# A change to a kernel

A Trainium2 kernel in raw Bass. Each change is traced through the code before it is run; then its result is given, and at the end why.

## The inputs

The reference program's inputs, by name, type and shape:

~~~text
x: float32 [8, 128, 512]
ctx_4096: float32 [8, 128, 512]
pos_BxS2: int32 [8, 128]
mask_BxSxS2_ik0: int32 [8, 128, 128]
g_xattn: float32 [1]
g_ffn: float32 [1]
L0_xattn_Wq: float32 [512, 4096]
L0_xattn_Wk: float32 [512, 1024]
L0_xattn_Wv: float32 [512, 1024]
L0_xattn_Wo: float32 [4096, 512]
L0_ffn_w12: float32 [1024, 512]
L0_ffn_b12: float32 [1024]
L0_ffn_w3: float32 [512, 512]
L0_ffn_b3: float32 [512]
~~~

## The kernel

This version passes the check below. Parts that the changes do not touch are left out, as marked.

~~~python
import concourse.bass as bass
import numpy as np
from concourse import mybir
from contextlib import ExitStack
F32 = mybir.dt.float32
F32R = mybir.dt.float32r
I32 = mybir.dt.int32
ALU = mybir.AluOpType
ACT = mybir.ActivationFunctionType
B, S, E = 8, 128, 512
H, KVH, D = 32, 8, 128
GH = H // KVH
KT = E // 128
TOK = B * S
HB = B // 2
HT = HB * S
MAX_POS, THETA = 512, 10000.0
EPS = 1e-5
SCORE_SCALE = -1.0 / float(np.sqrt(np.float32(D)))
MASKED = float(2.0 ** 100)
HUGE = float(3.0e38)
NEWTON = 3
NEWTON_OPS = 2 + 3 * NEWTON
UNITS = 2 * KVH
PAIRS = 2 * UNITS
KBLOCKS = UNITS
QBLOCKS = 4 * UNITS
# ... lines 28 to 35 stand in the diff
         ("K", 5, 0), ("V", 12), ("K", 5, 1), ("Q", 0), ("K", 6, 0), ("Q", 1), ("K", 6, 1), ("Q", 2), ("Q", 3),
         ("K", 7, 0), ("V", 13), ("K", 7, 1), ("V", 14), ("V", 15), ("Q", 4)]
K_ORDER = [blk[1:] for blk in STAGE if blk[0] == "K"]
ROT_ORDER = [blk for blk in STAGE if blk[0] != "V"]
TILES_AT = {-1: [("ctx", 0), ("ctx", 1), ("ctx", 2), ("ctx", 3)], 1: [("rope", 0), ("rope", 1)],
            2: [("ctx", 4), ("ctx", 5), ("ctx", 6), ("ctx", 7)], 5: [("rope", 2), ("rope", 3)],
            17: [("x", 0), ("x", 1)], 18: [("x", 2), ("x", 3)], 21: [("x", 4), ("x", 5)], 22: [("x", 6), ("x", 7)]}
TILES = [t for i in sorted(TILES_AT) for t in TILES_AT[i]]
H_T = len(TILES)
FFN_TILES = 12
LATE = 3
WARM = 8
WK_CHUNK = [0, 1, 6, 8, 12, 16, 18, 19]
WV_CHUNK = [[2, 3, 4, 5], [7, 9, 10, 11]]
WQ_CHUNK = [13, 14, 15, 17]
V_CHUNKS = sorted([0, 1, 2] + WV_CHUNK[1])
SPLITS_AT = {7: [6], 8: [7], 9: [8, 9], 10: [10], 11: [11], 13: [12], 14: [13], 15: [14], 16: [15],
             17: [16], 18: [17], 21: [18], 25: [19], 35: [20, 21, 22, 23]}
LOADS_AT = {0: [8], 1: [9], 2: [10], 3: [11], 4: [12], 5: [13], 7: [14], 8: [15], 9: [16], 10: [17], 11: [18],
            12: [19], 14: [20], 15: [21], 16: [22], 17: [23], 18: [24], 19: [25], 22: [26], 26: [27]}
Q_FIRST = [5, 6, 7]
def rope_table():
    inv_freq = (1.0 / THETA ** (np.arange(0, D, 2, dtype=np.float32) / np.float32(D))).astype(np.float32)
    angle = np.arange(MAX_POS, dtype=np.float32)[:, None] * inv_freq[None, :]
    c, s = np.cos(angle), np.sin(angle)
    return np.ascontiguousarray(np.concatenate([c, c, s, -s], axis=1).astype(np.float32))
def build(nc, x, ctx, pos, mask, g_x, g_f, Wq, Wk, Wv, Wo, w12, b12, w3, b3, out):
    table = nc.inline_tensor(rope_table(), "rope_table")
    table = table.ap() if hasattr(table, "ap") else table
    k_dram = nc.dram_tensor("k_scratch", [UNITS * 128, HB * 2 * S], F32, kind="Internal").ap()
    s_dram = nc.dram_tensor("s_scratch", [4 * 128, GH * S], F32, kind="Internal").ap()
    p_dram = nc.dram_tensor("p_scratch", [4 * 128, GH * S], F32, kind="Internal").ap()
    v_dram = nc.dram_tensor("v_scratch", [2 * KVH * 2 * 128, HB * D], F32, kind="Internal").ap()
    es = ExitStack()
    base = (nc.sbuf_base + 31) // 32 * 32
    at = {"top": base}
    def place(name, shape, dt, offset=None):
        size = int(np.prod(shape[1:])) * 4
        if offset is None:
            offset = at["top"]
            at["top"] += (size + 31) // 32 * 32
        at[name] = offset
        return nc.alloc_sbuf_tensor_at(name, shape, dt, offset=offset)
    def sem(name):
        return es.enter_context(nc.semaphore(name))
    with es:
        xT_hi, xT_lo = place("xT_hi", [128, KT, TOK], F32R), place("xT_lo", [128, KT, TOK], F32R)
        cT_hi, cT_lo = place("cT_hi", [128, KT, TOK], F32R), place("cT_lo", [128, KT, TOK], F32R)
        resid = place("resid", [128, B, E], F32)
# ... lines 85 to 91 left out
        k_parts = place("k_parts", [128, 2, HB, 2 * S], F32R)
        v_hi, v_lo = place("v_hi", [128, 2, HB, D], F32R), place("v_lo", [128, 2, HB, D], F32R)
# ... lines 94 to 122 left out
        ks_parts = place("ks_parts", [128, 2, HB, 2 * S], F32R, at["o_hi"])
# ... lines 124 to 182 left out
        pe_score, dve_masked, dve_mask = sems("pe_score", "dve_masked", "dve_mask")
# ... lines 184 to 200 left out
        def u(n):
            return n // 16, n // 2 % 8, n % 2
        def on_pe(n):
            return n < HEAD_T or n >= 4 * UNITS - TAIL_T
        def turned(n):
            return ST0 <= n < ST1
        def apart(t):
            return t.rearrange("p (b j a) -> p b a j", b=HB, j=4)
        def together(t):
            return t.rearrange("p (b a j) -> p b a j", b=HB, j=4)
        def masked_turn(n):
            return n + 1 if n < ST0 else n + 1 - (ST1 - ST0)
        def turn_of(n):
            return n + 1 if n < HEAD_T else HEAD_T + n - (4 * UNITS - TAIL_T) + 1
# ... lines 215 to 328 left out
        def _(sp):
# ... lines 330 to 407 left out
            def store_p(gg, c, k):
                n = n_of(gg, c, k)
                slot = 2 * (c % 2) + k
                sp.wait_ge(dve_pblk, n + 1 - HEAD_T)
                sp.dma_start(p_dram[slot * 128:(slot + 1) * 128, :], p_blk[:, k, :]).then_inc(p_stored[k], 16)
            def load_p(gg, c, k):
                n = n_of(gg, c, k)
                slot = 2 * (c % 2) + k
                sp.wait_ge(p_stored[k], 16 * swap_turn(gg, c))
                if not (isinstance(n, int) and n < HEAD_T + 2):
                    sp.wait_ge(act_pThi, n - 1)
                    sp.wait_ge(pool_pTlo, n - 1 - HEAD_T)
                sp.dma_start(p32[:, k, :].rearrange("p (i x) -> p i x", i=4),
                             p_dram[slot * 128:(slot + 1) * 128, :].rearrange("(i c) (j x) -> (c j) i x", i=4, j=4)).then_inc(p_loaded[k], 16)
# ... lines 422 to 427 left out
            def store_s(n):
                k, slot = n % 2, n % 4
                sp.wait_ge(dve_sblk, n + 1 - ST0)
                sp.dma_start(s_dram[slot * 128:(slot + 1) * 128, :], s_blk[:, k, :]).then_inc(s_stored[k], 16)
            def load_s(n):
                k, slot, m = n % 2, n % 4, (n - ST0) // 2
                sp.wait_ge(s_stored[k], 16 * (m + 1))
                if m:
                    sp.wait_ge(dve_mask, n - 1)
                sp.dma_start(s32[:, k, :].rearrange("p (j x) -> p j x", j=4),
                             s_dram[slot * 128:(slot + 1) * 128, :].rearrange("(j b) (i x) -> (b i) j x", j=4, i=4)).then_inc(s_loaded[k], 16)
# ... lines 439 to 683 left out
            load_next_chunk(40)
            store_p(*u(41))
            next_v(1, 5)
            store_s(43)
            load_p(*u(41))
            load_next_chunk(41)
            load_s(43)
            store_p(*u(42))
            store_s(44)
            load_p(*u(42))
            next_k(0, 6)
            load_s(44)
            store_p(*u(43))
            store_s(45)
            load_next_chunk(42)
            load_p(*u(43))
            load_next_chunk(43)
            load_s(45)
            store_p(*u(44))
            store_s(46)
            load_s(46)
            load_next_chunk(44)
            load_p(*u(44))
            store_p(*u(45))
            store_s(47)
            load_next_chunk(45)
            load_p(*u(45))
            next_v(0, 6)
            load_s(47)
            store_p(*u(46))
            store_s(48)
            next_k(1, 6)
            load_p(*u(46))
            load_s(48)
            store_p(*u(47))
            store_s(49)
            load_p(*u(47))
            load_next_chunk(46)
            load_s(49)
            load_next_chunk(47)
            store_p(*u(48))
            store_s(50)
            load_s(50)
            load_p(*u(48))
            load_next_chunk(48)
            store_p(*u(49))
            store_s(51)
            load_s(51)
            load_p(*u(49))
# ... lines 733 to 747 stand in the diff
            next_k(1, KVH - 1)
            bias3_load()
            next_v(0, KVH - 1)
            ffn_load(5)
            ffn_load(6)
            ffn_load(7)
            ffn_load(8)
            ffn_load(9)
            bias_load(0)
            next_v(1, KVH - 1)
            ffn_load(10)
            ffn_load(11)
            bias_load(1)
            store_out(0)
            store_out(1)
            store_out(2)
            store_out(3)
            store_out(4)
            store_out(5)
            store_out(6)
            store_out(7)
            sp.wait_ge(out_stored, 16 * B)
        @block.tensor
        def _(pe):
            def three(dst, st, mv_, start, stop):
                nc.tensor.matmul(dst, st[0], mv_[0], start=start, stop=False)
                nc.tensor.matmul(dst, st[0], mv_[1], start=False, stop=False)
                return nc.tensor.matmul(dst, st[1], mv_[0], start=False, stop=stop)
            def transpose4(dst, src):
                for t in range(4):
                    mm = nc.tensor.transpose(dst[:, t * 128:(t + 1) * 128], src(t), ident[:, :])
                return mm
            def tiles_done(t):
                pe.wait_ge(act_tile, t + 1)
                pe.wait_ge(dve_tile, lo_count(t))
            def tile(what, b):
                t = tile_of(what, b)
                if t >= 4:
                    tiles_done(t - 4)
                if what == "ctx":
                    pe.wait_ge(ctx_loaded[b], 16)
                    mm = transpose4(tile_bank(t), lambda k: ctx_raw[:, b, k * 128:(k + 1) * 128])
                elif what == "x":
                    pe.wait_ge(act_xn, b + 1)
                    mm = transpose4(tile_bank(t), lambda k: xnorm[:, b % 4, k * 128:(k + 1) * 128])
                else:
                    pe.wait_ge(rope_loaded[2 * b], 16)
                    pe.wait_ge(rope_loaded[2 * b + 1], 16)
                    mm = transpose4(tile_bank(t), lambda k: rope_tok[:, 2 * b + k % 2, (k // 2) * 128:(k // 2 + 1) * 128])
                mm.then_inc(pe_tile, 1)
            def k_block(r, kk, part=None):
                group, half = K_ORDER[kk]
                s = WK_CHUNK[group]
# ... lines 801 to 825 left out
            def q_block(gg, e, r=None):
                bank = (e if r is None else r) % 2
                r = KBLOCKS + 16 * gg + e if r is None else r
                if isinstance(gg, int) and 16 * gg + e < 8:
                    s = WQ_CHUNK[e % 4]
                else:
                    s = 16 * gg + 16 + 8 * (e // 8) + e % 4
                pe.wait_ge(act_whi, s + 1)
                pe.wait_ge(pool_wlo, pool_split(s))
                pe.wait_ge(dve_rot, r - 1)
                hi, lo = wq_parts(e % 4)
                half = (e // 4) % 2
                tk = slice(half * HT, (half + 1) * HT)
                for k in range(KT):
                    w = slice(k * 128, (k + 1) * 128)
                    mm = three(f_bank[bank][:, :], (hi[:, w], lo[:, w]), (xT_hi[:, k, tk], xT_lo[:, k, tk]), k == 0, k == KT - 1)
                mm.then_inc(pe_kq, 1)
            def warm(n):
                for _ in range(n):
                    nc.tensor.transpose(pv_bank[:, 0:128], ident[:, :], ident[:, :])
            pe.wait_ge(ident_done, 1)
            warm(WARM)
            tile("ctx", 0)
            warm(6)
            tile("ctx", 1)
            tile("ctx", 2)
            tile("ctx", 3)
            warm(3)
            tiles_done(tile_of("ctx", 1))
            k_block(0, 0, 0)
            tiles_done(tile_of("ctx", 3))
            kk = vi = r = 0
            for i, blk in enumerate(STAGE[:-1]):
                if blk[0] == "K":
                    if kk == 2:
                        tiles_done(tile_of("ctx", 7))
                    k_block(r, kk, 1 if kk == 0 else None)
                    kk += 1
                elif blk[0] == "V":
                    v_block(vi)
                    vi += 1
                else:
                    if blk[1] == 0:
                        tiles_done(tile_of("x", 7))
                    q_block(0, blk[1], r)
                r += blk[0] != "V"
                for what, b in TILES_AT.get(i, []):
                    tile(what, b)
            def scores(gg, c, k):
                n = n_of(gg, c, k)
                half, b = (c // 2) % 2, 2 * (c % 2) + k
                pe.wait_ge(act_qhi, n + 1)
                pe.wait_ge(pool_qlo, n + 1)
                if k == 0:
                    pe.wait_ge(k_loaded[half], 16 * (2 * gg + c // 4 + 1))
                if turned(n):
                    if n == ST0:
                        pe.wait_ge(dve_mask, ST0)
                    else:
                        pe.wait_ge(dve_sblk, n - ST0)
                    three(s_banks[:, 0:512], (k_parts[:, half, b, 0:S], k_parts[:, half, b, S:2 * S]),
                          (q_hi[:, k].rearrange("p h s -> p (h s)"), q_lo[:, k].rearrange("p h s -> p (h s)")), True, True).then_inc(pe_score, 1)
# ... lines 888 to 894 stand in the diff
                    nc.tensor.matmul(s_banks[:, 256 * h:256 * (h + 1)], q_hi[:, k, h, :], k_parts[:, half, b, :], start=True, stop=False)
                    mm = nc.tensor.matmul(s_banks[:, 256 * h:256 * h + 128], q_lo[:, k, h, :], k_parts[:, half, b, 0:128], start=False, stop=True)
                mm.then_inc(pe_score, 1)
            def prob_transpose(gg, c, k):
                n = n_of(gg, c, k)
                pe.wait_ge(pool_norm, n + 1)
                if n == 0:
                    pe.wait_ge(dve_vlo, 16)
                elif n > 4 * UNITS - TAIL_T or n < HEAD_T:
                    pe.wait_ge(act_pThi, n)
                    pe.wait_ge(dve_pTlo, turn_of(n) - 1)
                transpose4(t_bank, lambda h: prob[:, k, h, :]).then_inc(pe_pT, 1)
            def pv(gg, c, k):
                n = n_of(gg, c, k)
                half, b = (c // 2) % 2, 2 * (c % 2) + k
                pe.wait_ge(act_pThi, n + 1)
                if on_pe(n):
                    pe.wait_ge(dve_pTlo, turn_of(n))
                else:
                    pe.wait_ge(pool_pTlo, n + 1 - HEAD_T)
                if b == 0:
                    pe.wait_ge(v_loaded[half], 32 * (2 * gg + c // 4 + 1))
                if not (isinstance(n, int) and n == 0):
                    pe.wait_ge(act_ohi, n)
                    pe.wait_ge(dve_olo, n)
                three(pv_bank[:, :], (v_hi[:, half, b, :], v_lo[:, half, b, :]),
                      (pT_hi[:, k].rearrange("p h s -> p (h s)"), pT_lo[:, k].rearrange("p h s -> p (h s)")), True, True).then_inc(pe_pv, 1)
            def out_proj(gg, c, k):
                n = n_of(gg, c, k)
                s = 16 * gg + 16 + 8 * (c // 4) + GH + 3
                pe.wait_ge(act_ohi, n + 1)
                pe.wait_ge(dve_olo, n + 1)
                pe.wait_ge(act_whi, s + 1)
                pe.wait_ge(pool_wlo, pool_split(s))
                bank = bank_of_out(gg, c, k)
                if bank is not o_bank[k]:
                    pe.wait_ge(dve_rot, ROTS - 1 + k)
                elif isinstance(gg, int) and 8 * gg + c == PAIRS - 1:
                    pe.wait_ge(dve_acc, n - 1)
                else:
                    pe.wait_ge(dve_acc, n + 1)
                for h in range(GH):
                    mm = three(bank[:, :], (o_hi[:, k, h, :], o_lo[:, k, h, :]), wo_parts((c // 4) % 2, h), h == 0, h == GH - 1)
                mm.then_inc(pe_out, 1)
            def h_tile(b):
                pe.wait_ge(act_xn, B + b + 1)
                if b < 2:
                    pe.wait_ge(dve_mask, 8 * KVH)
                elif b < 4:
                    tiles_done(H_T + b - 2)
                elif b == 4:
                    pe.wait_ge(act_pThi, 8 * KVH)
                    pe.wait_ge(dve_pTlo, HEAD_T + TAIL_T)
# ... lines 948 to 989 left out
            prob_transpose(0, 0, 0)
# ... lines 991 to 994 left out
            prob_transpose(0, 0, 1)
# ... lines 996 to 1135 left out
            out_proj(*u(34))
            scores(*u(39))
            pv(*u(35))
            q_block(0, 44)
            out_proj(*u(35))
            pv(*u(36))
            scores(*u(40))
            q_block(0, 45)
            out_proj(*u(36))
            scores(*u(41))
            pv(*u(37))
            q_block(0, 46)
            scores(*u(42))
            out_proj(*u(37))
            pv(*u(38))
            q_block(0, 47)
            out_proj(*u(38))
            pv(*u(39))
            scores(*u(43))
            q_block(0, 48)
            out_proj(*u(39))
            scores(*u(44))
            pv(*u(40))
            q_block(0, 49)
            out_proj(*u(40))
            scores(*u(45))
            pv(*u(41))
            q_block(0, 50)
            out_proj(*u(41))
            scores(*u(46))
            pv(*u(42))
            q_block(0, 51)
            out_proj(*u(42))
            pv(*u(43))
            scores(*u(47))
            q_block(0, 52)
            out_proj(*u(43))
            scores(*u(48))
            pv(*u(44))
            q_block(0, 53)
            out_proj(*u(44))
            pv(*u(45))
            scores(*u(49))
            q_block(0, 54)
            q_block(0, 55)
            pv(*u(46))
            scores(*u(50))
            out_proj(*u(45))
            pv(*u(47))
# ... lines 1185 to 1218 stand in the diff
            q_block(0, 63)
            pv(3, 3, 1)
            prob_transpose(3, 4, 1)
            scores(3, 5, 1)
            out_proj(3, 3, 0)
            pv(3, 4, 0)
            out_proj(3, 3, 1)
            prob_transpose(3, 5, 0)
            scores(3, 6, 0)
            pv(3, 4, 1)
            out_proj(3, 4, 0)
            prob_transpose(3, 5, 1)
            scores(3, 6, 1)
            pv(3, 5, 0)
            out_proj(3, 4, 1)
            scores(3, 7, 0)
            prob_transpose(3, 6, 0)
            pv(3, 5, 1)
            out_proj(3, 5, 0)
            prob_transpose(3, 6, 1)
            scores(3, 7, 1)
            pv(3, 6, 0)
            out_proj(3, 5, 1)
            prob_transpose(3, 7, 0)
            pv(3, 6, 1)
            out_proj(3, 6, 0)
            pv(3, 7, 0)
            prob_transpose(3, 7, 1)
            out_proj(3, 6, 1)
            h_tile(0)
            pv(3, 7, 1)
            h_tile(1)
            out_proj(3, 7, 0)
            h_tile(2)
            h_tile(3)
            out_proj(3, 7, 1)
            up(0, 0)
            up(0, 1)
            h_tile(4)
            h_tile(5)
            up(0, 2)
            h_tile(6)
            h_tile(7)
            up(0, 3)
            up(1, 0)
            up(1, 1)
            up(1, 2)
            up(1, 3)
            down(0, 0)
# ... lines 1268 to 1275 left out
        def _(act):
# ... lines 1277 to 1335 left out
            def exps(gg, c, k):
                n = n_of(gg, c, k)
                act.wait_ge(dve_mask, n + 1)
# ... lines 1339 to 1399 left out
            def mask_columns(half):
                if half:
                    act.wait_ge(dve_mask, ST0)
                else:
                    act.wait_ge(dve_pTlo, HEAD_T)
                hi(mask_bank[half].rearrange("p (b j a) -> p b j a", b=HB, j=4),
                   mfill[:, HB * half:HB * half + HB, :].rearrange("p b (a j) -> p b j a", j=4), act_mask2)
# ... lines 1407 to 1788 left out
        def _(pool):
# ... lines 1790 to 1839 left out
            def pT_lo_split(gg, c, k):
                pool.wait_ge(act_pThi, n_of(gg, c, k) + 1)
                pool.wait_ge(pe_pv, n_of(gg, c, k) - 1)
                nc.gpsimd.tensor_tensor(heads_by_q_block(pT_lo[:, k]), by_q_block(p32[:, k]), heads_by_q_block(f32(pT_hi[:, k])),
                                        ALU.subtract).then_inc(pool_pTlo, 1)
# ... lines 1845 to 2089 left out
            pT_lo_split(*u(42))
            split_chunk(*pair_chunks(*u(43)[:2])[1])
            q_lo_split(*u(46))
            norm(*u(44))
            pT_lo_split(*u(43))
            q_lo_split(*u(47))
            split_chunk(*pair_chunks(*u(44)[:2])[0])
            add_q(0, 50)
            norm(*u(45))
            add_q(0, 51)
            split_chunk(*pair_chunks(*u(45)[:2])[1])
            q_lo_split(*u(48))
            pT_lo_split(*u(44))
            norm(*u(46))
            split_chunk(*pair_chunks(*u(46)[:2])[0])
            add_q(0, 52)
            pT_lo_split(*u(45))
            q_lo_split(*u(49))
            norm(*u(47))
            add_q(0, 53)
            pT_lo_split(*u(46))
            q_lo_split(*u(50))
            norm(*u(48))
            add_q(0, 54)
            split_chunk(*pair_chunks(*u(47)[:2])[1])
            pT_lo_split(*u(47))
            q_lo_split(*u(51))
            norm(*u(49))
            split_chunk(*pair_chunks(*u(48)[:2])[0])
            add_q(0, 55)
            split_chunk(*pair_chunks(*u(49)[:2])[1])
            pT_lo_split(*u(48))
            q_lo_split(*u(52))
            norm(*u(50))
            add_q(0, 56)
            pT_lo_split(*u(49))
            split_chunk(*pair_chunks(*u(50)[:2])[0])
            norm(*u(51))
            pT_lo_split(*u(50))
            add_q(0, 57)
            q_lo_split(*u(53))
            q_lo_split(3, 3, 0)
            norm(3, 2, 0)
            pT_lo_split(3, 1, 1)
            split_chunk(*pair_chunks(3, 1)[1])
            split_chunk(*pair_chunks(3, 2)[0])
            pT_lo_split(3, 2, 0)
            q_lo_split(3, 3, 1)
            add_q(0, 58)
# ... lines 2139 to 2153 stand in the diff
            add_q(0, 63)
            norm(3, 5, 0)
            ffn_lo(0)
            q_lo_split(3, 6, 0)
            q_lo_split(3, 6, 1)
            q_lo_split(3, 7, 0)
            norm(3, 5, 1)
            q_lo_split(3, 7, 1)
            norm(3, 6, 0)
            ffn_lo(1)
            ffn_lo(2)
            ffn_lo(3)
            norm(3, 6, 1)
            norm(3, 7, 0)
            ffn_lo(4)
            ffn_lo(5)
            ffn_lo(6)
            norm(3, 7, 1)
            ffn_lo(7)
            ffn_lo(8)
            ffn_lo(9)
            ffn_lo(10)
            ffn_lo(11)
        @block.vector
        def _(dve):
            dve.sem_inc(dve_acc, 2)
            dve.wait_ge(pos_loaded, 16)
            nc.vector.tensor_scalar(posf, pos_raw[:, :], 0.0, float(MAX_POS), ALU.is_lt, ALU.mult).then_inc(dve_small, 1)
            dve.wait_ge(dve_small, 1)
            nc.vector.tensor_tensor(posf, posf, pos_raw[:, :], ALU.add).then_inc(dve_small, 1)
            dve.wait_ge(dve_small, 2)
            nc.vector.tensor_scalar(pos_fix[:, :], posf, 0.0, float(MAX_POS - 1), ALU.max, ALU.min).then_inc(dve_small, 1)
            def lo(dst, src, hi_part, s):
                nc.vector.tensor_tensor(dst, src, f32(hi_part), ALU.subtract).then_inc(s, 1)
            def stats_of(b, s_cnt):
                nc.vector.bn_stats(stats, resid[:, b, :]).then_inc(dve_st, 1)
                dve.wait_ge(dve_st, s_cnt + 1)
                nc.vector.bn_aggr(mv[:, b, :], stats).then_inc(dve_st, 1)
                dve.wait_ge(dve_st, s_cnt + 2)
            def newton_op(op, done):
                op.then_inc(dve_newton, 1)
                dve.wait_ge(dve_newton, done)
            def inv_std_begin(b0, b1, done):
                v, y = var[:, b0:b1], rstd[:, b0:b1]
                newton_op(nc.vector.tensor_scalar(v, mv[:, b0:b1, 1], EPS, None, ALU.add), done + 1)
                newton_op(nc.vector.tensor_scalar(y.bitcast(I32), v.bitcast(I32), -0.5, float(0x5F3759DF), ALU.mult, ALU.add), done + 2)
            def newton_step(b0, b1, done, step):
                v, y, t = var[:, b0:b1], rstd[:, b0:b1], newton[:, b0:b1]
                done += 2 + 3 * step
# ... lines 2203 to 2285 left out
            def prob_free(n):
                if HEAD_T <= n < HEAD_T + 2:
                    dve.wait_ge(pe_pT, n - 1)
                elif n - 2 >= 4 * UNITS - TAIL_T:
                    dve.wait_ge(pe_pT, turn_of(n - 2))
                elif n >= HEAD_T:
                    dve.wait_ge(dve_pblk, n - 1 - HEAD_T)
            def score_blocks(gg, c, k):
                n = n_of(gg, c, k)
                dve.wait_ge(pe_score, n + 1)
                if n >= ST0 + 2:
                    dve.wait_ge(s_stored[k], 16 * ((n - ST0) // 2))
                nc.vector.transpose(s_blk[:, k, :].rearrange("p (i h a) -> p i h a", i=4, h=GH),
                                    s_banks[:, 0:512].rearrange("p (h i b) -> p i h b", h=GH, i=4)).then_inc(dve_sblk, 1)
            def mask_turned(gg, c, k):
                n = n_of(gg, c, k)
                dve.wait_ge(s_loaded[k], 16 * ((n - ST0) // 2 + 1))
                prob_free(n)
                if n == ST0:
                    dve.wait_ge(act_mask2, 1)
                elif n == ST0 + HB:
                    dve.wait_ge(act_mask2, 2)
                scores = s32[:, k, :].rearrange("p (j h a) -> p h j a", j=4, h=GH)
                fill = mask_bank[n % B // HB].rearrange("p (b j a) -> p b j a", b=HB, j=4)[:, n % HB]
                for h in range(GH):
                    op = nc.vector.tensor_tensor_reduce(prob[:, k, h, :].rearrange("p (j a) -> p j a", j=4), fill, scores[:, h], 1.0, HUGE,
                                                        ALU.add, ALU.min, nmin[k][:, h:h + 1])
                op.then_inc(dve_mask, 1)
            def mask_first(gg, c, k):
                n = n_of(gg, c, k)
                dve.wait_ge(pe_score, n + 1)
                prob_free(n)
                b = (2 * c + k) % B
                if isinstance(n, int) and n == 0:
                    dve.wait_ge(dve_small, 4)
                nc.vector.tensor_tensor(prob[:, k], s_parts[:, :, 1, :], mfill[:, b, :].unsqueeze(1).to_broadcast([128, GH, S]),
                                        ALU.add).then_inc(dve_masked, 1)
            def mask_rest(gg, c, k):
                n = n_of(gg, c, k)
                dve.wait_ge(dve_masked, masked_turn(n))
                dve.sem_inc(dve_go, 1)
                for h in range(GH):
                    op = nc.vector.tensor_tensor_reduce(prob[:, k, h, :], s_parts[:, h, 0, :], prob[:, k, h, :], 1.0, HUGE,
                                                        ALU.add, ALU.min, nmin[k][:, h:h + 1])
                op.then_inc(dve_mask, 1)
            def mask_scores(gg, c, k):
                mask_first(gg, c, k)
                mask_rest(gg, c, k)
            def recip(gg, c, k):
                dve.wait_ge(act_exp, n_of(gg, c, k) + 1)
                nc.vector.reciprocal(rrow[k], psum_row[k]).then_inc(dve_recip, 1)
            def p_blocks(gg, c, k):
                n = n_of(gg, c, k)
                dve.wait_ge(pool_norm, n + 1)
                if isinstance(n, int) and n < HEAD_T + 2:
                    dve.wait_ge(pool_klo, UNITS)
                else:
                    dve.wait_ge(p_stored[k], 16 * swap_turn(gg, c) - 16)
                keys = prob[:, k].rearrange("p h (j a) -> p j h a" if turned(n) else "p h (a j) -> p j h a", j=4)
                nc.vector.transpose(p_blk[:, k, :].rearrange("p (j h b) -> p j h b", j=4, h=GH),
                                    keys).then_inc(dve_pblk, 1)
            def pT_lo_split(gg, c, k):
                dve.wait_ge(act_pThi, n_of(gg, c, k) + 1)
                lo(pT_lo[:, k], k4(t_bank[:, :]), pT_hi[:, k], dve_pTlo)
            def o_lo_split(gg, c, k):
                dve.wait_ge(act_ohi, n_of(gg, c, k) + 1)
                lo(o_lo[:, k], k4(pv_bank[:, :]), o_hi[:, k], dve_olo)
            def add_out(gg, c, k):
                b = (2 * c + k) % B
                dve.wait_ge(pe_out, n_of(gg, c, k) + 1)
                nc.vector.scalar_tensor_tensor(out=resid[:, b, :], in0=bank_of_out(gg, c, k)[:, :], scalar=tg_x, in1=resid[:, b, :],
                                               op0=ALU.mult, op1=ALU.add).then_inc(dve_acc, 1)
            def h_stats(b):
                dve.wait_ge(dve_acc, 2 + 8 * (KVH - 1) + b + 1)
                stats_of(b, 2 * B + 2 * b)
            def h_lo(b):
                dve.wait_ge(act_tile, H_T + b + 1)
                sl = slice(b * 128, (b + 1) * 128)
                lo(xT_lo[:, :, sl], k4(h_bank(b)[:, :]), xT_hi[:, :, sl], dve_tile)
# ... lines 2365 to 2370 stand in the diff
            def gate(i):
                dve.wait_ge(act_silu, i + 1)
                if i >= 2:
                    dve.wait_ge(act_ghi, i - 1)
                    dve.wait_ge(dve_glo, i - 1)
                nc.vector.scalar_tensor_tensor(out=t_sin[:, i % 2, :], in0=up_bank[2 * (i % 2) + 1], scalar=b12_col[:, 4 + i % 4:5 + i % 4],
                                               in1=t_cos[:, i % 2, :], op0=ALU.add, op1=ALU.mult).then_inc(dve_gate, 1)
            def gated_lo(i):
                a_hi, a_lo = (wo_hi, wo_lo) if i < 4 else (act1_hi, act1_lo)
                dve.wait_ge(act_ghi, i + 1)
                lo(a_lo[:, i % 4, :], t_sin[:, i % 2, :], a_hi[:, i % 4, :], dve_glo)
            def bias3(n):
                if n == 0:
                    dve.wait_ge(bias3_loaded, 16)
                dve.wait_ge(dve_acc, 8 * KVH + 2)
                nc.vector.scalar_tensor_tensor(out=resid[:, n, :], in0=b3_row[:, :], scalar=tg_f, in1=resid[:, n, :],
                                               op0=ALU.mult, op1=ALU.add).then_inc(dve_b3, 1)
            def result(n):
                dve.wait_ge(pe_down, n + 1)
                dve.wait_ge(dve_b3, n + 1)
                nc.vector.scalar_tensor_tensor(out=resid[:, n, :], in0=o_bank[n % 2][:, :], scalar=tg_f, in1=resid[:, n, :],
                                               op0=ALU.mult, op1=ALU.add).then_inc(dve_out, 1)
            dve.wait_ge(act_small, 1)
            mask_scores(0, 0, 0)
            recip(0, 0, 0)
            rot_cos(len(ROT_ORDER) - 1, (len(ROT_ORDER) - 1) % 2, 1, False, True)
            rot_sin((len(ROT_ORDER) - 1) % 2, 1, False)
            mask_scores(0, 0, 1)
            pT_lo_split(0, 0, 0)
            cos_q(0, 5)
            sin_q(5)
            recip(0, 0, 1)
            cos_q(0, 6)
            mask_scores(0, 1, 0)
            sin_q(6)
            cos_q(0, 7)
            sin_q(7)
            pT_lo_split(0, 0, 1)
            recip(0, 1, 0)
            cos_q(0, 8)
            sin_q(8)
            o_lo_split(0, 0, 0)
            mask_scores(0, 1, 1)
            p_blocks(0, 1, 0)
            score_blocks(0, 2, 0)
            cos_q(0, 9)
            sin_q(9)
            add_out(0, 0, 0)
# ... lines 2419 to 2741 left out
            mask_turned(*u(44))
            cos_q(0, 50)
            add_out(*u(40))
            recip(*u(44))
            sin_q(50)
            p_blocks(*u(44))
            add_out(*u(41))
            score_blocks(*u(46))
            o_lo_split(*u(42))
            mask_turned(*u(45))
            cos_q(0, 51)
            recip(*u(45))
            sin_q(51)
            p_blocks(*u(45))
            add_out(*u(42))
            score_blocks(*u(47))
            mask_turned(*u(46))
            o_lo_split(*u(43))
            recip(*u(46))
            cos_q(0, 52)
            sin_q(52)
            add_out(*u(43))
            p_blocks(*u(46))
            score_blocks(*u(48))
            o_lo_split(*u(44))
            mask_turned(*u(47))
            cos_q(0, 53)
            recip(*u(47))
            sin_q(53)
            p_blocks(*u(47))
            add_out(*u(44))
            score_blocks(*u(49))
            mask_turned(*u(48))
            o_lo_split(*u(45))
            cos_q(0, 54)
            recip(*u(48))
            sin_q(54)
            p_blocks(*u(48))
            score_blocks(*u(50))
            mask_turned(*u(49))
            o_lo_split(*u(46))
            cos_q(0, 55)
            recip(*u(49))
            add_out(*u(45))
            o_lo_split(*u(47))
            sin_q(55)
            p_blocks(*u(49))
            score_blocks(*u(51))
            mask_turned(*u(50))
# ... lines 2791 to 2796 stand in the diff
            mask_turned(*u(51))
            o_lo_split(*u(48))
            cos_q(0, 57)
            sin_q(57)
# ... lines 2801 to 2839 stand in the diff
            sin_q(61)
            sin_q(62)
            add_out(3, 2, 1)
            recip(3, 4, 1)
            mask_scores(3, 5, 0)
            o_lo_split(3, 3, 0)
            pT_lo_split(3, 4, 0)
            ffn_tile(4)
            ffn_tile(5)
            cos_q(0, 63)
            sin_q(63)
            o_lo_split(3, 3, 1)
            recip(3, 5, 0)
            mask_scores(3, 5, 1)
            pT_lo_split(3, 4, 1)
            ffn_tile(6)
            add_out(3, 3, 0)
            recip(3, 5, 1)
            o_lo_split(3, 4, 0)
            mask_scores(3, 6, 0)
            pT_lo_split(3, 5, 0)
            o_lo_split(3, 4, 1)
            add_out(3, 3, 1)
            add_out(3, 4, 0)
            recip(3, 6, 0)
            mask_scores(3, 6, 1)
            pT_lo_split(3, 5, 1)
            o_lo_split(3, 5, 0)
            h_stats(0)
            recip(3, 6, 1)
            add_out(3, 4, 1)
            mask_scores(3, 7, 0)
            pT_lo_split(3, 6, 0)
            o_lo_split(3, 5, 1)
            h_stats(1)
            add_out(3, 5, 0)
            recip(3, 7, 0)
            pT_lo_split(3, 6, 1)
            mask_scores(3, 7, 1)
            o_lo_split(3, 6, 0)
            h_stats(2)
            add_out(3, 5, 1)
            recip(3, 7, 1)
            h_stats(3)
            o_lo_split(3, 6, 1)
            pT_lo_split(3, 7, 0)
            inv_std_begin(0, 4, NEWTON_OPS)
            newton_step(0, 4, NEWTON_OPS, 0)
            newton_step(0, 4, NEWTON_OPS, 1)
# ... lines 2889 to 2899 left out
            ffn_tile(7)
            ffn_tile(8)
# ... lines 2902 to 2905 left out
            ffn_tile(9)
# ... lines 2907 to 2918 left out
            ffn_tile(10)
            gated_lo(0)
            h_lo(4)
            ffn_tile(11)
# ... lines 2923 to 2971 left out
~~~

## The check

Each version is built for the chip and then run in the instruction-level simulator with its race detector on. The run must end, and the outputs must be finite and agree with the reference within bounds. A version can fail by a data race, a semaphore race, a deadlock, NaN or inf, wrong values, a read of memory that it has not written, or a refusal by the build. The simulator fills memory that was never written with NaN and refuses most reads of bytes that still belong to an earlier tile.

## Change 1, to the kernel above

~~~diff
--- before.py
+++ after.py
@@ -28,8 +28,8 @@
 ROTS = KBLOCKS + QBLOCKS
 RAW = 8
 CHUNKS = 16 + 8 * KVH
-HEAD_T, TAIL_T = 2, 11
-ST0, ST1 = 4, 52
+HEAD_T, TAIL_T = 2, 8
+ST0, ST1 = 4, 56
 STAGE = [("K", 0, 0), ("K", 1, 0), ("V", 0), ("V", 1), ("V", 2), ("V", 3),
          ("K", 0, 1), ("V", 4), ("K", 1, 1), ("V", 5), ("K", 2, 0), ("V", 6), ("K", 2, 1), ("V", 7),
          ("K", 3, 0), ("V", 8), ("K", 3, 1), ("V", 9), ("K", 4, 0), ("V", 10), ("K", 4, 1), ("V", 11),
@@ -733,15 +733,29 @@
             ffn_load(0)
             load_next_chunk(49)
             store_p(*u(50))
+            store_s(52)
             load_p(*u(50))
+            load_s(52)
             load_next_chunk(50)
             ffn_load(1)
             store_p(*u(51))
+            store_s(53)
             next_v(1, 6)
             load_p(3, 1, 1)
+            load_s(53)
             store_p(3, 2, 0)
+            store_s(54)
             next_k(0, 7)
             load_p(3, 2, 0)
+            load_s(54)
+            store_p(*u(53))
+            store_s(55)
+            load_p(*u(53))
+            load_s(55)
+            store_p(*u(54))
+            load_p(*u(54))
+            store_p(*u(55))
+            load_p(*u(55))
             ffn_load(2)
             ffn_load(3)
             ffn_load(4)
@@ -888,7 +902,7 @@
                     return
                 if n == ST1:
                     pe.wait_ge(dve_sblk, ST1 - ST0)
-                    pe.wait_ge(dve_mask, ST1 - HB)
+                    pe.wait_ge(dve_mask, ST1)
                 elif n >= 1:
                     pe.wait_ge(dve_mask, n)
                 for h in range(GH):
@@ -1185,34 +1199,31 @@
             scores(*u(51))
             out_proj(*u(46))
             q_block(0, 56)
+            scores(*u(52))
             out_proj(*u(47))
             pv(*u(48))
             q_block(0, 57)
-            scores(*u(52))
             pv(*u(49))
+            scores(*u(53))
             out_proj(*u(48))
             out_proj(3, 0, 1)
             pv(3, 1, 0)
             q_block(0, 58)
+            scores(*u(54))
             q_block(0, 59)
             pv(3, 1, 1)
-            scores(3, 2, 1)
+            scores(*u(55))
             out_proj(3, 1, 0)
             out_proj(3, 1, 1)
             pv(3, 2, 0)
-            scores(3, 3, 0)
             q_block(0, 60)
-            scores(3, 3, 1)
-            prob_transpose(3, 2, 1)
             q_block(0, 61)
-            prob_transpose(3, 3, 0)
             pv(3, 2, 1)
+            out_proj(3, 2, 0)
+            q_block(0, 62)
             scores(3, 4, 0)
-            out_proj(3, 2, 0)
+            out_proj(3, 2, 1)
             scores(3, 4, 1)
-            prob_transpose(3, 3, 1)
-            q_block(0, 62)
-            out_proj(3, 2, 1)
             scores(3, 5, 0)
             prob_transpose(3, 4, 0)
             pv(3, 3, 0)
@@ -2139,15 +2150,18 @@
             add_q(0, 59)
             norm(3, 2, 1)
             norm(3, 3, 0)
+            pT_lo_split(3, 2, 1)
             q_lo_split(3, 4, 0)
             q_lo_split(3, 4, 1)
             norm(3, 3, 1)
             split_chunk(*pair_chunks(3, 2)[1])
             split_chunk(*pair_chunks(3, 3)[0])
+            pT_lo_split(3, 3, 0)
             add_q(0, 60)
             norm(3, 4, 0)
             q_lo_split(3, 5, 0)
             add_q(0, 61)
+            pT_lo_split(3, 3, 1)
             add_q(0, 62)
             norm(3, 4, 1)
             q_lo_split(3, 5, 1)
@@ -2365,6 +2379,8 @@
             def ffn_tile(t):
                 src, loaded, count = ffn_raw(t)
                 dve.wait_ge(loaded, count)
+                if t == 0:
+                    dve.wait_ge(dve_mask, ST1)
                 if t == RAW:
                     dve.wait_ge(pe_kq, ROTS)
                 nc.vector.transpose(ffn_f32(t).rearrange("p k (j b) -> p k j b", j=4), src.rearrange("p (j k a) -> p k j a", j=4, k=4)).then_inc(dve_ftile, 1)
@@ -2791,6 +2807,7 @@
             cos_q(0, 56)
             recip(*u(50))
             sin_q(56)
+            score_blocks(*u(52))
             add_out(*u(46))
             p_blocks(*u(50))
             add_out(*u(47))
@@ -2801,39 +2818,42 @@
             recip(*u(51))
             o_lo_split(3, 0, 1)
             p_blocks(*u(51))
-            mask_scores(3, 2, 0)
+            score_blocks(*u(53))
+            mask_turned(3, 2, 0)
             add_out(*u(48))
             add_out(3, 0, 1)
             o_lo_split(3, 1, 0)
             recip(3, 2, 0)
             p_blocks(3, 2, 0)
             cos_q(0, 58)
-            mask_scores(3, 2, 1)
+            score_blocks(*u(54))
+            mask_turned(3, 2, 1)
             o_lo_split(3, 1, 1)
-            ffn_tile(0)
             cos_q(0, 59)
+            score_blocks(*u(55))
             add_out(3, 1, 0)
-            ffn_tile(1)
-            ffn_tile(2)
             recip(3, 2, 1)
             sin_q(58)
             sin_q(59)
-            mask_scores(3, 3, 0)
+            p_blocks(3, 2, 1)
+            mask_turned(3, 3, 0)
             add_out(3, 1, 1)
             o_lo_split(3, 2, 0)
-            ffn_tile(3)
             recip(3, 3, 0)
-            pT_lo_split(3, 2, 1)
-            mask_scores(3, 3, 1)
+            mask_turned(3, 3, 1)
+            ffn_tile(0)
+            ffn_tile(1)
+            p_blocks(3, 3, 0)
             cos_q(0, 60)
             sin_q(60)
+            recip(3, 3, 1)
+            p_blocks(3, 3, 1)
+            ffn_tile(2)
+            ffn_tile(3)
             mask_scores(3, 4, 0)
-            recip(3, 3, 1)
-            pT_lo_split(3, 3, 0)
             o_lo_split(3, 2, 1)
             mask_scores(3, 4, 1)
             recip(3, 4, 0)
-            pT_lo_split(3, 3, 1)
             cos_q(0, 61)
             cos_q(0, 62)
             add_out(3, 2, 0)
~~~

### Trace

1. Hunks in order.
- Constants: `TAIL_T` 11→8 (first tail unit 53→56), `ST1` 52→56. Touches `on_pe`, `turned`, `masked_turn`, `turn_of` and every wait built on them.
- SP: adds `store_s`/`load_s` for 52..55 and `store_p`/`load_p` for 53..55 (`s_blk`, `s32`, `p_blk`, `p32`, DRAM slots).
- PE `scores`: the `n == ST1` wait becomes `dve_mask >= ST1`.
- PE order: scores 52..55 move; `prob_transpose` of 53, 54, 55 goes.
- Pool: three `pT_lo_split` calls, units 53..55.
- `ffn_tile`: at t=0, `dve_mask >= ST1`.
- DVE: `score_blocks` 52..55, `mask_scores` 52..55 become `mask_turned`, `p_blocks` 53..55 added, DVE `pT_lo_split` 53..55 removed, `ffn_tile` 0..3 later.

2. Counts. `u(52)=(3,2,0)`, `u(55)=(3,3,1)`, `u(56)=(3,4,0)`. `masked_turn(56)=56+1-52=5`; four `mask_first` calls ran for 0..3, so the fifth is unit 56. `turn_of(56)=2+56-56+1=3`, `turn_of(63)=10`, and `h_tile(4)` waits for `HEAD_T + TAIL_T`=10. Removed DVE splits 53..55 and added Pool splits 53..55 agree: `pv` of 55 waits for `pool_pTlo >= 54`, and Pool runs units 2..55, which is 54.

3. PE on `s_banks`. `scores(52)` waits for `dve_sblk >= 48`; `score_blocks(51)` is number 48. `scores(55)` waits for 51, which is `score_blocks(54)`. `scores(56)` waits for 52 blocks and 56 masks. Could the untransposed scores of 56 overwrite a mask bank still in use? `mask_turned` picks `mask_bank[n % B // HB]`; units 52..55 give half 1, so the last half-1 read is unit 55, and `pe.wait_ge(dve_mask, ST1)` covers it. Half 0 is last read by unit 51; `prob_transpose(56)` waits for `pool_norm >= 57`, far beyond. Whichever bank each half aliases, both are covered.

4. `prob` reuse. `mask_turned(54)` waits for `dve_pblk >= 51`, which is `p_blocks(52)`; `mask_turned(55)` for 52, `p_blocks(53)`, issued before. `mask_scores(57)`: 55 is not in the tail, so it waits for 54, which is `p_blocks(55)`, issued before it. `mask_scores(58)` waits for `pe_pT >= 3`, the transpose of 56. The transpose of 57 waits for `dve_pTlo >= 3`. All match.

5. SP slots. `s_dram` slot n%4: `store_s(55)` reuses that of 51. `load_s(53)`, earlier on SP, waits for `dve_mask >= 52`, so unit 51 has been read. `s_blk`: `score_blocks(55)` waits for `s_stored[1] >= 16*25`, the store of 53. `p_dram`: `store_p(55)` reuses slot 3 of unit 51; `load_p(53)` before it waits for `pool_pTlo >= 50`, the split of 51, hence its load. `p32[:,1]` for 55: `load_p(55)` waits for `act_pThi >= 54` and `pool_pTlo >= 52`, both unit 53. The Trainium skill's DMA page says the same queue does not order two DMAs; every pair here goes through a semaphore.

6. Can the queues lock? DVE: `score_blocks(52)`, `p_blocks(50)`, `mask_turned(51)`, `p_blocks(51)`, `score_blocks(53)`, `mask_turned(52)`. SP: `store_p(50)`, `store_s(52)`, `load_p(50)`, `load_s(52)`. Block 52 precedes p-block 50 on DVE, so both stores clear. `load_s(52)` needs mask 50, done. `score_blocks(53)` needs `scores(53)`, after `pv` 49 and `scores(52)`; `q_lo_split(53)` sits on Pool after `add_q(0, 57)`, whose `sin_q(57)` precedes. It clears.

7. Unit 54 and 55 region. `score_blocks(55)` needs `scores(55)`, which needs `pool_qlo >= 56`; Pool must first do `pT_lo_split(52)`, needing `load_p(52)`. SP before it: `store_p(52)`, `store_s(54)`, `next_k(0, 7)`. `p_blocks(52)` and `score_blocks(54)` both precede `score_blocks(55)` on DVE. No cycle shows. `mask_turned(54)` needs `load_s(54)`, directly after `load_p(52)`. `o_lo_split(52)` needs `pv` 52, behind `scores(55)` and out_proj 50, 51; those need `add_out` 48 and 49, done earlier. `mask_turned(55)` needs `load_s(55)`, behind `load_p(53)`, whose `p_blocks(53)` is before `mask_turned(54)`.

8. Onward. `p_blocks(55)` needs norm 55; Pool before it runs `pT_lo_split(53)` (load 53, `pe_pv >= 52`) and q splits 56, 57. `q_block(0, 62)` waits for rotation 60, `sin_q(60)` after `p_blocks(54)`. `scores(56)` follows out_proj 52 and q 62; both are met before `mask_scores(56)`. `scores(57)` follows out_proj 53, which needs `o_lo_split(53)`, placed before `mask_scores(57)`, and `add_out` 51. Then `pT_lo_split(54)` needs `pe_pv >= 53`, `pv` 52; `pv` 54 follows the transpose of 56, whose norm 56 comes after that split. Split 55 needs `pv` 53. It runs through.

9. `ffn_tile(2)` and `(3)` wait for loads now behind `load_p(55)`. That load needs the unit-53 splits and `p_blocks(55)`, which precedes `ffn_tile(2)` on DVE. No loop.

10. Memory under the FFN tiles. Could `ffn_tile(0)` overwrite `s32` being read by unit 55? The skill's Vector page warns that the engine's drain is no visibility fence; the new `dve.wait_ge(dve_mask, ST1)` requires all 56 masks, and masks imply `s_loaded`, hence `s_stored`. So `s32` and `s_blk` are both free. `p_blk`: the load of FFN tile 2 is issued after SP has waited for the stores of 54 and 55, so tiles 2 on are safe there.

11. `p32` now lives until Pool's split of 55, while `ffn_tile(5)` follows only `o_lo_split(54)`, which orders the split of 54. `ffn_f32` is defined in left-out lines, so whether a tile lies on `p32[:,1]` cannot be told. The printed lines show no such overlap.

12. ACT's instruction order is left out and unaltered. `act_pThi`, `act_exp` and `act_ohi` for 53..55 keep their numbers. Would an ACT read of FFN tile 0 placed before exps 54 lock? It would, since `ffn_tile(0)` now follows `recip(54)`; Pool's `ffn_lo(0)` comes after norm 58, which suggests a late ACT read, but the line is not printed.

13. Operands. `mask_turned`, `score_blocks` and the Pool split (SBUF `p32` and `pT` only, no PSUM, which the skill's PSUM page forbids to GpSimd) are forms already defined. `p_blocks(53)` takes the `"p h (j a)"` layout through `turned(n)`, matching what `mask_turned` writes.

14. Weighing. Every printed count agrees, and no cycle or unordered pair was found. The riskiest new access is `scores(56)` writing `s_banks` over a possible mask bank, closed by `pe.wait_ge(dve_mask, ST1)`. What remains is the unseen FFN tile placement (a race) and ACT order (a deadlock). The forecast is a pass.

Verdict before the run: it passes the check (chance of passing: 72 in 100).

### Result

The version passed the check.

## Why change 1 passed

A near version deadlocked:

~~~text
DeadlockException: Deadlock detected!
simulate(): machine quiescent with 6 timeline(s) still parked — deadlock:
  Core 0: PL waits for DVE, DVE waits for PE, PE waits for PL.
  Core 0: PL is stuck at I-7509 (TensorTensor, kernel.py:1850): dve_recip (Sem193) is 55 and must be >= 56. DVE I-9135 (Reciprocal, kernel.py:2350) would add 1, but comes 11 instructions after I-9126, where DVE is stuck; 8 more instructions would add to it.
  Core 0: DVE is stuck at I-9126 (EventSemaphore, just before kernel.py:2335): pe_score (Sem189) is 56 and must be >= 57. PE I-4453 (Matmult, kernel.py:910) would add 1, but comes 40 instructions after I-4405, where PE is stuck; 7 more instructions would add to it.
[cut]
~~~

From that version to this one:

~~~diff
--- before.py
+++ after.py
@@ -753,12 +753,12 @@
             load_p(*u(53))
             load_s(55)
+            store_p(*u(54))
+            load_p(*u(54))
+            store_p(*u(55))
+            load_p(*u(55))
             ffn_load(2)
             ffn_load(3)
             ffn_load(4)
             next_k(1, KVH - 1)
-            store_p(*u(54))
-            load_p(*u(54))
-            store_p(*u(55))
-            load_p(*u(55))
             bias3_load()
             next_v(0, KVH - 1)
@@ -2151,8 +2151,8 @@
             norm(3, 2, 1)
             norm(3, 3, 0)
+            pT_lo_split(3, 2, 1)
             q_lo_split(3, 4, 0)
             q_lo_split(3, 4, 1)
             norm(3, 3, 1)
-            pT_lo_split(3, 2, 1)
             split_chunk(*pair_chunks(3, 2)[1])
             split_chunk(*pair_chunks(3, 3)[0])
@@ -2847,9 +2847,9 @@
             cos_q(0, 60)
             sin_q(60)
+            recip(3, 3, 1)
+            p_blocks(3, 3, 1)
             ffn_tile(2)
             ffn_tile(3)
             mask_scores(3, 4, 0)
-            recip(3, 3, 1)
-            p_blocks(3, 3, 1)
             o_lo_split(3, 2, 1)
             mask_scores(3, 4, 1)
~~~

The tightest place is the change of unit 55 from the plain to the turned path, where three in-order queues meet. In the near version Pool reached `norm(3, 3, 1)` before `pT_lo_split(3, 2, 1)`. The message shows it needing `dve_recip` 56, which is `recip(3, 3, 1)`. DVE had placed that reciprocal after `mask_scores(3, 4, 0)`, whose `mask_first` waits for `pe_score` 57, that is `scores(3, 4, 0)`. On PE those scores stand behind `pv(3, 2, 1)`, which waits for `pool_pTlo` 52, the split of unit 53 that Pool had not reached. The message does not print PE's wait; `pv(3, 2, 1)` is the likely one.

This version cuts the cycle twice. `pT_lo_split(3, 2, 1)` now stands before `norm(3, 3, 1)`, and `recip(3, 3, 1)` and `p_blocks(3, 3, 1)` stand before `mask_scores(3, 4, 0)`. By the printed waits either cut alone would open this cycle; not run. The deciding rule comes from the code and message: a wait holds back everything later on its engine, so an increment placed behind a wait that depends on it never comes.

On a chip. No chip run of this version is shown, and a pass in the simulator leaves that open.

The trace in hindsight. The forecast was right. Step 8 decided it, with the order "Pool before it runs pT_lo_split(53)" and the wait of `p_blocks(55)` on norm 55. It did not name `pv(3, 2, 1)` ahead of `scores(3, 4, 0)` on PE, nor `recip(3, 3, 1)` ahead of `mask_scores(3, 4, 0)` on DVE, the two links the near version turned into a cycle. Steps 11 and 12 rested on left-out lines: the FFN tile placement and the ACT order. The pass settles both doubts for the simulator only.

To carry over. When units move between code paths and their split, reciprocal and norm are reordered on several in-order queues, follow each moved wait round: for the increment it needs, list what stands before it on its own engine, and check that none of that waits, directly or through another engine, for an increment that stands behind the moved wait on the first engine.
